# A change to a kernel

A Trainium2 kernel in raw Bass. Each change is traced through the code before it is run; then its result is given, and at the end why.

## The inputs

The reference program's inputs, by name, type and shape:

~~~text
L0_attn_a_x: float32 [8, 1024, 128]
L0_attn_a_Wqkv: float32 [384, 128]
L0_attn_a_bqkv: float32 [384]
L0_attn_a_gq: float32 [128]
L0_attn_a_gk: float32 [128]
L0_attn_a_Wout: float32 [128, 128]
L0_attn_a_bout: float32 [128]
L0_attn_a_gout: float32 [128]
L0_attn_b_time_decay: float32 [128]
L0_attn_b_time_first: float32 [128]
L0_attn_b_time_mix_k: float32 [1, 1, 128]
L0_attn_b_time_mix_v: float32 [1, 1, 128]
L0_attn_b_time_mix_r: float32 [1, 1, 128]
L0_attn_b_Wk: float32 [128, 128]
L0_attn_b_Wv: float32 [128, 128]
L0_attn_b_Wr: float32 [128, 128]
L0_attn_b_Wo: float32 [128, 128]
L0_ffn_Wr: float32 [8, 128]
L0_ffn_br: float32 [8]
L0_ffn_Wl1: float32 [8, 128, 512]
L0_ffn_bl1: float32 [8, 512]
L0_ffn_Wl2: float32 [8, 256, 128]
L0_ffn_bl2: float32 [8, 128]
L0_ffn_biases_N: float32 [8]
~~~

## The kernel

This version passes the check below. Parts that the changes do not touch are left out, as marked.

~~~python
from contextlib import ExitStack
import concourse.bass as bass
from concourse import mybir
F32 = mybir.dt.float32
F32R = mybir.dt.float32r
BF16 = mybir.dt.bfloat16
I32 = mybir.dt.int32
U32 = mybir.dt.uint32
ALU = mybir.AluOpType
ACT = mybir.ActivationFunctionType
AX = mybir.AxisListType
P = 128
BATCH, SEQ, D = 8, 1024, 128
TOKENS = BATCH * SEQ
TPC = 4
CHUNK = TPC * P
HALVES = SEQ // CHUNK
# ... lines 18 to 25 left out
XROWS = XPARTS * P
REGION = TOKENS + XROWS
# ... lines 28 to 41 left out
K_ID, K_TRI, K_BLOCK = 0, P, 2 * P
# ... lines 43 to 49 left out
V_DECAY, V_FIRST, V_MIXK, V_MIXV, V_MIXR = range(5)
def program(nc, x, cosine, sine, consts, w_qkv, w_out, g_qk, g_qk_swapped, g_out, bias_cols, w_router,
            router_rows, w_up, w_down, up_bias, down_bias, channel, w_k, w_v, w_r, w_o, out):
    with ExitStack() as ctx:
        def sb(name, shape, dt=F32):
            return ctx.enter_context(nc.sbuf_tensor(name, shape, dt))
        def sem(name):
            return ctx.enter_context(nc.semaphore(name))
        def sem2(name):
            return [sem(f"{name}{c}") for c in range(HALVES)]
# ... lines 60 to 62 left out
        x3_dram = dram("x3_dram", [TOKENS, D])
# ... lines 64 to 75 left out
        gqks_sb = sb("gqks_sb", [P, 2 * D])
        gout_sb = sb("gout_sb", [P, D])
# ... lines 78 to 83 stand in the diff
        ones_bf = sb("ones_bf", [P, P], BF16)
        tri_bf = sb("tri_bf", [P, P], BF16)
        ones8 = sb("ones8", [P, NE])
        ln_eps = sb("ln_eps", [P, 1])
        rms_eps = sb("rms_eps", [P, 1])
        ch_sb = sb("ch_sb", [P, 5])
        w_sb = sb("w_sb", [P, 1])
        exp_decay = sb("exp_decay", [P, 1])
# ... lines 92 to 95 left out
        wo_sb = sb("wo_sb", [P, D])
        tail_rows = sb("tail_rows", [P, ROW_W])
        ident = k_sb[:, K_ID:K_ID + P]
# ... lines 99 to 106 stand in the diff
        stats = halves("stats", [P, TPC, 6])
        moment = halves("moment", [P, TPC, 2])
        dev = halves("dev", [P, TPC])
        rstd = halves("rstd", [P, TPC])
        shift = halves("shift", [P, TPC])
        shift2 = halves("shift2_", [P, TPC])
        stats2 = halves("stats2_", [P, TPC, 6])
        moment2 = halves("moment2_", [P, TPC, 2])
        dev2 = halves("dev2_", [P, TPC])
        rstd2 = halves("rstd2_", [P, TPC])
        hffn_t = halves("hffn_t", [P, CHUNK])
# ... lines 118 to 121 left out
        rope2 = sb("rope2", [P, TPC, 2 * D])
# ... lines 123 to 176 left out
        result_row = [sb(f"result_row{i}", [P, XPARTS], I32) for i in range(SLOTS)]
        ytile = [sb(f"ytile{i}", [P, XPARTS, D]) for i in range(SLOTS)]
# ... lines 179 to 191 stand in the diff
        qf_t, attn_t = halves("qf_t", [P, CHUNK]), halves("attn_t", [P, CHUNK])
        pair2 = lambda name, shape, dt: [sb(f"{name}{i}", shape, dt) for i in range(2)]
# ... lines 194 to 196 left out
        expo = sb("expo", [P, 4, SEQ])
# ... lines 198 to 204 left out
        tiles4 = lambda a: a.rearrange("p (j n) -> p j n", j=TPC)
        ps_half = [bank[0], bank[1]]
# ... lines 207 to 217 left out
        ps_r = pair(0)
        ps_turn3 = bank[3]
        ps_k, ps_v = pair(4), pair(6)
# ... lines 221 to 224 left out
        x_loaded, xold_loaded, x_stored = sem2("x_loaded"), sem2("xold_loaded"), sem2("x_stored")
        var_ready, dev_ready, h_ready, h_turned, ht_ready = (
            sem2("var_ready"), sem2("dev_ready"), sem2("h_ready"), sem2("h_turned"), sem2("ht_ready"))
# ... lines 228 to 232 left out
        out_ready, outdev_ready, xres_ready = sem2("out_ready"), sem2("outdev_ready"), sem2("xres_ready")
        scale_ready, scale2_ready = sem2("scale_ready"), sem2("scale2_ready")
        var2_ready, dev2_ready, h2_ready, h2_turned, h2t_ready = (
            sem2("var2_ready"), sem2("dev2_ready"), sem2("h2_ready"), sem2("h2_turned"), sem2("h2t_ready"))
        score_ready, member_ready, rank_ready = sem("score_ready"), sem("member_ready"), sem("rank_ready")
        place_ready = sem("place_ready")
        queued = [sem2(f"queued{s}_") for s in range(2)]
        seen_ready, count_ready, tail_ready, tails_queued = (
            sem("seen_ready"), sem("count_ready"), sem("tail_ready"), sem("tails_queued"))
        table_ready, gate_in, gate_exp = sem("table_ready"), sem("gate_in"), sem("gate_exp")
        xtile_in = [sem(f"xtile_in{i}") for i in range(SLOTS)]
        xt_ready, bias_ready = sem("xt_ready"), sem("bias_ready")
        tile_up_in = [sem(f"tile_up_in{i}") for i in range(WSLOTS)]
        xtile_turned, up_ready, silu_ready, gated_ready = (
            sem("xtile_turned"), sem("up_ready"), sem("silu_ready"), sem("gated_ready"))
        y_ready, ytile_ready = sem("y_ready"), sem("ytile_ready")
        y_stored = [sem(f"y_stored{i}") for i in range(SLOTS)]
        results_in, place_taken = sem2("results_in"), sem("place_taken")
# ... lines 251 to 260 stand in the diff
        final_weighted, final_first, final_ready = sem("final_weighted"), sem("final_first"), sem("final_ready")
        block = ctx.enter_context(nc.Block())
        def rows(dram_ap, chunk):
            return dram_ap[bass.ds(chunk * CHUNK, CHUNK), :].rearrange("(j p) d -> p j d", p=P)
        FIRST, SECOND = 0, 1
        PLACE_STEPS = 3
        SCATTERS = 16 * TPC * TOPK
        def queued_by(batches):
            return batches * SCATTERS + 16
# ... lines 270 to 288 left out
        def _(sp):
# ... lines 290 to 303 left out
            def store(c, m, dst, row):
                sp.wait_ge(xres_ready[c], m)
                sp.dma_start(rows(dst, row * HALVES + c), xres[c][:]).then_inc(x_stored[c], 16)
            def tails(f):
                sp.wait_ge(tail_ready, f + 1)
                for e in range(NE):
                    row = sp.value_load(tail_i[0:1, e:e + 1], min_val=0, max_val=NE * REGION - XROWS)
                    sp.dma_start(queue_dram[bass.ds(row, XROWS), :].rearrange("(h p) w -> p h w", p=P),
                                 tail_rows[:, None, :].to_broadcast([P, XPARTS, ROW_W])).then_inc(tails_queued, 16)
# ... lines 313 to 320 stand in the diff
                    row = sp.value_load(tile_row[0:1, bass.ds(t, 1)], min_val=0, max_val=NE * REGION - XROWS)
                    sp.dma_start(xtile[i][:], queue_dram[bass.ds(row, XROWS), :].rearrange("(h p) w -> p h w", p=P)).then_inc(xtile_in[i], 16)
                for t in range(SLOTS):
                    load(t, t)
                def reload(n, i):
                    sp.wait_ge(gated_ready, done(f, n * STEP + i) + GATED_FIRST)
# ... lines 327 to 344 left out
            with sp.Fori(1, BATCH - 1) as m:
                for c in range(HALVES):
                    sp.wait_ge(h_ready[c], m + 1)
                    sp.dma_start(xin[c][:], rows(x, m * HALVES + (HALVES + c))).then_inc(x_loaded[c], 16)
                next_residual(m)
            next_residual(BATCH - 1)
            for c in range(HALVES):
                store(c, BATCH, x1_dram, BATCH - 1)
                sp.wait_ge(x_stored[c], 16 * (BATCH + 1))
                sp.dma_start(xin[c][:], rows(x1_dram, c)).then_inc(x_loaded[c], 16)
            experts(FIRST)
            def load_sums(m):
                for c in range(HALVES):
# ... lines 358 to 372 stand in the diff
            experts(SECOND)
            def load_final(i, chunk):
                load_results(chunk, final_y[i], final_in[i])
            def store_final(i, chunk):
                sp.dma_start(rows(out, chunk), final_out[i][:]).then_inc(out_stored[i], 16)
            for i in range(RING):
                load_final(i, i)
            with sp.Fori(1, CHUNKS // RING) as n:
                for i in range(RING):
                    sp.wait_ge(final_ready, n * RING + (i + 1 - RING))
# ... lines 383 to 390 left out
        def _(pool):
# ... lines 392 to 406 left out
            def scatter(m, s, paced):
                pool.wait_ge(place_ready, m)
                pool.sem_inc(place_taken, 1)
                for c in range(HALVES):
                    for j in range(TPC):
                        if paced and c + j:
                            pace(m, c * TPC + j)
                            pool.sem_inc(place_taken, 1)
                        for k in range(TOPK):
                            at = (c * TPC + j) * TOPK + k
                            nc.gpsimd.indirect_dma_start(
                                queue_dram, bass.IndirectOffsetOnAxis(ap=place_i[s][:, at:at + 1], axis=0),
                                hffn[s][c][:, j, :], None).then_inc(queued[s][c], 16)
# ... lines 420 to 435 left out
            for c in range(HALVES):
                for s in range(2):
                    pool.dma_start(queue_dram[bass.ds((2 * s + c + 1) * REGION - 1, 1), :], tail_rows[0:1, :]).then_inc(queued[s][c], 16)
            for i in range(SLOTS):
                pool.dma_start(result_dram[bass.ds(NO_RESULT + P + i, 1), :], tail_rows[0:1, 0:D]).then_inc(y_stored[i], 16)
            with pool.Fori(0, 2) as n:
                scatter(n * 2 + 1, 1, True)
                scatter(n * 2 + 2, 0, True)
            scatter(5, 1, True)
            scatter(6, 0, False)
# ... lines 446 to 472 stand in the diff
            step = [0]
            def begin():
                act.sem_clear(act_step)
                step[0] = 0
            def settle(ins):
                step[0] += 1
                ins.then_inc(act_step, 1)
                act.wait_ge(act_step, step[0])
# ... lines 481 to 486 stand in the diff
                    last = nc.scalar.activation(dst[c][:, j, 0:D], src[c][:, j, :], ACT.Identity, bias=shift[c][:, j:j + 1], scale=rstd[c][:, j:j + 1])
                last.then_inc(normed[c], 1)
            def copy_turned(c, m, done, src, dst, ready):
                act.wait_ge(done[c], m)
                nc.scalar.activation(dst, src, ACT.Copy).then_inc(ready[c], 1)
            def empty_qkv(m, tiles):
                for tile in tiles:
                    c, j = divmod(tile, TPC)
                    act.wait_ge(qkv_done, m * BT + (tile + 1 - BT))
                    nc.scalar.activation(qkv[c][:, j, 0:3 * D], ps_qkv[j % 2][:, 0:3 * D], ACT.Copy).then_inc(qkv_taken, 1)
# ... lines 497 to 511 left out
            def scale_relu(c, m):
                act.wait_ge(rotated_ready[c], m)
                act.wait_ge(qkrstd_ready[c], m)
                for half, dst, ready in ((1, kf[c], kf_ready[c]), (0, qf[c], qf_ready[c])):
                    for j in range(TPC):
                        last = nc.scalar.activation(dst[:, j, :], rotated[c][:, j, half * D:(half + 1) * D], ACT.Relu,
                                                    scale=qk_rstd[c][:, half, j:j + 1])
# ... lines 519 to 598 left out
            def weight(m):
                nc.scalar.activation(gate[:].rearrange("p (j k) -> p j k", k=TOPK),
                                     gate_all[:, bass.ds(m * BT - BT, BT), :], ACT.Copy).then_inc(gate_taken, 1)
                act.wait_ge(gate_taken, m)
                for c in range(HALVES):
                    act.wait_ge(results_in[c], m * 16)
                    weigh(back_x[c], gate[:, c * TPC * TOPK:(c + 1) * TPC * TOPK], weighted[c])
                act.wait_ge(weighted[HALVES - 1], m)
            def weight_final(n):
                nc.scalar.activation(gate4[:].rearrange("p (j k) -> p j k", k=TOPK),
                                     gate_all[:, bass.ds(n * (RING * TPC) - RING * TPC, RING * TPC), :], ACT.Copy).then_inc(gate_taken, 1)
                act.wait_ge(gate_taken, n + BATCH)
                for i in range(RING):
# ... lines 612 to 662 stand in the diff
                attention(m, m + 1, m + 2)
            attention(BATCH - 1, BATCH, None)
            attention(BATCH, None, None)
            plan(FIRST)
# ... lines 667 to 680 stand in the diff
            with act.Fori(1, CHUNKS // RING + 1) as n:
                weight_final(n)
        @block.tensor
        def _(pe):
# ... lines 685 to 688 left out
            def bias(dst, column, width, stop):
# ... lines 690 to 723 left out
            def turn_for_router(c, m, s):
                pe.wait_ge(h2_ready[c], m)
                turn(ps_half[c], hffn[s][c]).then_inc(h2_turned[c], 1)
            def scores(m):
                for c in range(HALVES):
                    pe.wait_ge(h2t_ready[c], m)
                    for j in range(TPC):
                        last = nc.tensor.matmul(ps_score[:, c * TPC + j, :], hffn_t[c][:, j * P:(j + 1) * P], wrouter_sb[:],
                                                start=True, stop=True)
                last.then_inc(score_ready, 1)
            def ranks(m):
                pe.wait_ge(member_ready, m)
                nc.tensor.matmul(ps_rank, tri_bf[:], member[:], start=True, stop=False)
                for j in range(BT - 1):
                    nc.tensor.matmul(ps_rank[:, j + 1:, :], ones_bf[:],
                                     member[:, j:j + 1, :].to_broadcast([P, BT - 1 - j, NE]), start=False, stop=False)
                nc.tensor.matmul(ps_rank, ones_bf[:], seen[:, None, :].to_broadcast([P, BT, NE]),
                                 start=False, stop=True).then_inc(rank_ready, 1)
# ... lines 742 to 820 left out
            def turn_in(m):
                for c in range(HALVES):
                    pe.wait_ge(h_ready[c], m)
                    if c:
                        pe.wait_ge(ht_ready[0], m)
                    turn(ps_turn3, hmix[c]).then_inc(h_turned[c], 1)
            def project(dst, i, halves=range(HALVES)):
                for c in halves:
                    part = dst[:, c * CHUNK:(c + 1) * CHUNK]
# ... lines 830 to 864 stand in the diff
                turn(ps_turn[c], hmix[c]).then_inc(h_turned[c], 1)
            pe.wait_ge(setup_done, 1)
# ... lines 867 to 870 left out
            with pe.Fori(0, BATCH // 2 - 1) as n:
                attention(n * 2 + 1, n * 2 + 2, n * 2 + 3, 1)
                attention(n * 2 + 2, n * 2 + 3, n * 2 + 4, 0)
            attention(BATCH - 1, BATCH, None, 1)
            attention(BATCH, None, None, 0)
# ... lines 876 to 887 stand in the diff
        def _(dve):
            step = [0]
            def begin():
                dve.sem_clear(dve_step)
                step[0] = 0
            def mark(ins):
                step[0] += 1
                ins.then_inc(dve_step, 1)
                return step[0]
            def need(count):
                dve.wait_ge(dve_step, count)
            def settle(ins):
                need(mark(ins))
# ... lines 901 to 910 left out
            def moments(src, stats, moment, ready):
                counted = []
                for c in both:
                    for j in range(TPC):
                        last = nc.vector.bn_stats(stats[c][:, j, :], src[c][:, j, :])
                    counted.append(mark(last))
                for c in both:
                    need(counted[c])
# ... lines 919 to 936 stand in the diff
                    dve.wait_ge(dev_ready[c], m)
                    inverted.append(mark(nc.vector.reciprocal(rstd[c][:], dev[c][:])))
                for c in both:
                    need(inverted[c])
                    for j in range(TPC):
                        last = nc.vector.tensor_scalar(dst[c][:, j, 0:D], src[c][:, j, :], moment[c][:, j, 0:1], rstd[c][:, j:j + 1],
                                                       ALU.subtract, ALU.mult)
                    last.then_inc(ready[c], 1)
            def normalise_in(m):
                normalise(m, xin, moment, dev_ready, dev, rstd, hmix, h_ready)
            def normalise_for_experts(m, s, before):
# ... lines 948 to 958 stand in the diff
                settle(nc.vector.tensor_tensor(biased[:], score[:], rows_sb[:, None, NE:2 * NE].to_broadcast([P, BT, NE]), ALU.add))
                nc.vector.tensor_copy(score_all[:, bass.ds(at, BT), :], score[:])
                for j in range(BT):
                    last = nc.vector.max(top8[:, j, :], biased[:, j, :])
                settle(last)
# ... lines 964 to 970 left out
                nc.vector.tensor_tensor(member[:], onehot[:, :, 0, :], onehot[:, :, 1, :], ALU.add).then_inc(member_ready, 1)
# ... lines 972 to 974 left out
            def place(m, s):
                dve.wait_ge(rank_ready, m)
                nc.vector.tensor_reduce(seen_new[:], member[:].rearrange("p j e -> p e j"), AX.X, ALU.add)
                nc.vector.tensor_tensor(place8[:], ps_rank, k_sb[:, None, K_REGION:K_REGION + NE].to_broadcast([P, BT, NE]), ALU.add).then_inc(place_step, 1)
                dve.wait_ge(place_step, m * PLACE_STEPS - 2)
                nc.vector.tensor_tensor(seen[:], seen[:], seen_new[:], ALU.add).then_inc(seen_ready, 1)
                nc.vector.tensor_tensor(picked[:], onehot[:], place8[:, :, None, :].to_broadcast([P, BT, TOPK, NE]), ALU.mult).then_inc(place_step, 1)
                dve.wait_ge(place_step, m * PLACE_STEPS - 1)
                nc.vector.tensor_reduce(place_f[:], picked[:], AX.X, ALU.add).then_inc(place_step, 1)
                dve.wait_ge(place_step, m * PLACE_STEPS)
                nc.vector.tensor_copy(place_i[s][:], place_f[:].rearrange("p j k -> p (j k)")).then_inc(place_ready, 1)
            def plan(f):
# ... lines 987 to 1008 left out
                settle(nc.vector.tensor_tensor(row_g, row_f, tile_at[0:1], ALU.add))
                nc.vector.tensor_scalar(tile_row[:], row_g, last_row[0:1, :], None, ALU.min).then_inc(table_ready, 1)
                settle(nc.vector.tensor_reduce(top_all[:], score_all[:], AX.X, ALU.max))
                nc.vector.tensor_tensor(small_a, score_all[:], top_all[:, :, None].to_broadcast([P, TILES, NE]), ALU.subtract).then_inc(gate_in, 1)
# ... lines 1013 to 1018 stand in the diff
                settle(nc.vector.reciprocal(gate_sum[:], gate_sum[:]))
                nc.vector.tensor_tensor(gate_all[:], gate_w[:], gate_sum[:, :, None].to_broadcast([P, TILES, TOPK]), ALU.mult).then_inc(gates_ready, 1)
# ... lines 1021 to 1104 left out
            def attention(done, turned, ahead, s=0, before=0):
# ... lines 1106 to 1111 left out
                if ahead is not None:
                    for c in both:
                        dve.wait_ge(x_loaded[c], ahead * 16)
# ... lines 1115 to 1119 left out
                if turned is not None:
                    dve.wait_ge(vk_ready, turned)
                    nc.vector.tensor_tensor(state[:, 0:D], ps_vk[:, 0:D], k_sb[:, K_BLOCK:K_BLOCK + P], ALU.mult)
                    nc.vector.tensor_scalar(state[:, D:RES_W], k_sb[:, K_HEAD:K_HEAD + HEADS], ps_vk[:, D:D + 1], None, ALU.mult).then_inc(state_ready, 1)
                if ahead is not None:
                    rotate(0, ahead)
                if done is not None:
# ... lines 1127 to 1148 stand in the diff
                nc.vector.tensor_tensor(ev, expo[:, 3, :], ps_v, ALU.mult).then_inc(ev_ready, 1)
            def states(row):
# ... lines 1151 to 1160 stand in the diff
                den_done = mark(nc.vector.tensor_tensor(y_den, expo[:, 0, :], den[:, before], ALU.mult))
                need(num_done)
                nc.vector.tensor_tensor(y_num, y_num, y_b, ALU.add)
# ... lines 1164 to 1195 stand in the diff
            moments(xin, stats, moment, var_ready)
            nc.vector.memset(ones_bf[:], 1.0)
# ... lines 1198 to 1223 left out
            for c in range(HALVES):
                dve.sem_inc(x_stored[c], 16)
# ... lines 1226 to 1235 left out
            attention(BATCH - 1, BATCH, None, 1, BATCH // 2 - 1)
            attention(BATCH, None, None, 0, BATCH // 2 - 1)
# ... lines 1238 to 1253 stand in the diff
            for chunk in range(CHUNKS):
                n, i = divmod(chunk, RING)
# ... lines 1256 to 1264 left out
                nc.vector.tensor_tensor(final_out[i][:], final_out[i][:], y[:, :, 1, :], ALU.add).then_inc(final_ready, 1)
def kernel(**inputs):
# ... lines 1267 to 1284 left out
    part, feature = np.arange(P), np.arange(D)
# ... lines 1286 to 1319 left out
~~~

## The check

Each version is built for the chip and then run in the instruction-level simulator with its race detector on. The run must end, and the outputs must be finite and agree with the reference within bounds. A version can fail by a data race, a semaphore race, a deadlock, NaN or inf, wrong values, a read of memory that it has not written, or a refusal by the build. The simulator fills memory that was never written with NaN and refuses most reads of bytes that still belong to an earlier tile.

## Change 1, to the kernel above

~~~diff
--- before.py
+++ after.py
@@ -78,6 +78,7 @@
         rope_c = sb("rope_c", [P, SEQ // P, 2 * D])
         rope_s = sb("rope_s", [P, SEQ // P, 2 * D])
         bias_sb = sb("bias_sb", [P, B_ALL // P])
+        neg_w, neg_first = sb("neg_w", [P, 1]), sb("neg_first", [P, 1])
         bias_left = sb("bias_left", [P, B_ALL // P])
         bias_parts = sb("bias_parts", [P, 3, B_ALL // P], BF16)
         bias_rows = sb("bias_rows", [P, B_ALL], BF16)
@@ -99,8 +100,8 @@
         halves = lambda name, shape, dt=F32: [sb(f"{name}{c}", shape, dt) for c in range(HALVES)]
         xin = halves("xin", [P, TPC, D])
         xold = halves("xold", [P, TPC, D])
-        xsum = xold
         xmid = halves("xmid", [P, TPC, D])
+        xsum = [xold, xmid]
         xres = halves("xres", [P, TPC, D])
         hmix = halves("hmix", [P, TPC, D])
         hffn = [halves(f"hffn{s}_", [P, TPC, ROW_W]) for s in range(2)]
@@ -179,13 +180,12 @@
         back_x = [qkv[c][:].rearrange("p j n -> p (j n)")[:, 0:TPC * TOPK * D].rearrange("p (m d) -> p m d", d=D) for c in range(HALVES)]
         gate = sb("gate", [P, BT * TOPK])
         gate4 = sb("gate4", [P, RING * TPC * TOPK])
-        final_out = xsum + xmid
+        final_out = xold + xmid
         hseq = sb("hseq", [P, 1 + SEQ])
         top = sb("top", [P, 1 + SEQ])
         y_num, y_den = (rope_c[:, i * TPC:(i + 1) * TPC, :].rearrange("p j n -> p (j n)") for i in range(2))
         y_b, e_r = (rope_s[:, i * TPC:(i + 1) * TPC, :].rearrange("p j n -> p (j n)") for i in range(2))
         gap, ev = (a[:].rearrange("p j n -> p (j n)") for a in rotated)
-        gap_past = rope2[:].rearrange("p j n -> p (j n)")
         rwkv = squares[:].rearrange("p a j n -> p (a j n)")
         hmix_t = halves("hmix_t", [P, CHUNK])
         qf, attn = halves("qf", [P, TPC, D]), halves("attn", [P, TPC, D])
@@ -251,10 +251,10 @@
         gates_ready, gate_taken, weighted, first_added, xsum_ready = (
             sem("gates_ready"), sem("gate_taken"), sem2("weighted"), sem2("first_added"), sem2("xsum_ready"))
         k_ready, v_ready, r_ready = sem("k_ready"), sem("v_ready"), sem("r_ready")
-        past_expo, past_ex, now_expo, gap_ready, now_ex, er_ready = (
-            sem("past_expo"), sem("past_ex"), sem("now_expo"), sem("gap_ready"), sem("now_ex"), sem("er_ready"))
+        past_ex, gap_ready, now_ex, er_ready = sem("past_ex"), sem("gap_ready"), sem("now_ex"), sem("er_ready")
+        clamped, den_ready, root_ready, inverted = sem("clamped"), sem("den_ready"), sem("root_ready"), sem("inverted")
         ev_ready = sem("ev_ready")
-        xold_copied = sem2("xold_copied")
+        summed = sem2("summed")
         rwkv_ready, mixed_ready = sem2("rwkv_ready"), sem2("mixed_ready")
         final_in, out_stored = ([sem(f"{name}{i}") for i in range(RING)] for name in ("final_in", "out_stored"))
         final_x_in = sem("final_x_in")
@@ -313,8 +313,8 @@
             def experts(f):
                 tails(f)
                 for c in range(HALVES):
-                    sp.wait_ge(queued[0][c], queued_by(BATCH // 2 + f * BATCH))
-                    sp.wait_ge(queued[1][c], queued_by(BATCH // 2))
+                    for s in range(2):
+                        sp.wait_ge(queued[s][c], queued_by((f + 1) * BATCH // 2))
                 sp.wait_ge(tails_queued, 16 * NE * (f + 1))
                 sp.wait_ge(table_ready, f + 1)
                 def load(t, i):
@@ -358,15 +358,17 @@
                     sp.wait_ge(xsum_ready[c], m)
                     sp.dma_start(xin[c][:], rows(x1_dram, m * HALVES + c)).then_inc(x_loaded[c], 16)
                     load_results(m * HALVES + c, back_x[c], results_in[c])
+            def store_sums(b):
+                for c in range(HALVES):
+                    store(c, b + BATCH, x3_dram, b - 1)
             load_sums(1)
-            with sp.Fori(BATCH + 1, 2 * BATCH - 1) as m:
-                load_sums(m - (BATCH - 1))
-                for c in range(HALVES):
-                    store(c, m, x3_dram, m - (1 + BATCH))
+            load_sums(2)
+            with sp.Fori(1, BATCH - 2) as b:
+                store_sums(b)
+                load_sums(b + 2)
+            for b in range(BATCH - 2, BATCH + 1):
+                store_sums(b)
             for c in range(HALVES):
-                store(c, 2 * BATCH - 1, x3_dram, BATCH - 2)
-            for c in range(HALVES):
-                store(c, 2 * BATCH, x3_dram, BATCH - 1)
                 sp.wait_ge(x_stored[c], 16 * (2 * BATCH + 1))
             for chunk in range(CHUNKS):
                 sp.dma_start(final_x[chunk], rows(x3_dram, chunk)).then_inc(final_x_in, 16)
@@ -446,27 +448,31 @@
             scatter(7, 1, False)
             scatter(8, 0, False)
             experts(FIRST)
-            def combine(c, m):
-                pool.wait_ge(x_loaded[c], m * 16 + 16 * BATCH)
-                pool.wait_ge(weighted[c], m)
+            def combine(c, b, s):
+                pool.wait_ge(x_loaded[c], b * 16 + 16 * BATCH)
+                pool.wait_ge(weighted[c], b)
                 y = back_x[c].rearrange("p (j k) d -> p j k d", k=TOPK)
-                nc.gpsimd.tensor_tensor(xsum[c][:], xin[c][:], y[:, :, 0, :], ALU.add).then_inc(first_added[c], 1)
-                pool.wait_ge(first_added[c], m)
-                nc.gpsimd.tensor_tensor(xsum[c][:], xsum[c][:], y[:, :, 1, :], ALU.add).then_inc(xsum_ready[c], 1)
-            def next_sums(m):
-                for c in range(HALVES):
-                    pool.wait_ge(xold_copied[c], m)
-                    pool.wait_ge(h_ready[c], m + BATCH)
+                total = xsum[s][c]
+                nc.gpsimd.tensor_tensor(total[:], xin[c][:], y[:, :, 0, :], ALU.add).then_inc(first_added[c], 1)
+                pool.wait_ge(first_added[c], b)
+                nc.gpsimd.tensor_tensor(total[:], total[:], y[:, :, 1, :], ALU.add).then_inc(xsum_ready[c], 1)
+            def sums(b, s):
+                for c in range(HALVES):
+                    pool.wait_ge(summed[c], b - 2)
                     pool.sem_inc(place_taken, 1)
-                    combine(c, m + 1)
-            for c in range(HALVES):
-                combine(c, 1)
-            next_sums(1)
-            with pool.Fori(BATCH + 1, 2 * BATCH - 1) as m:
-                next_sums(m - (BATCH - 1))
-                scatter(m, 0, False)
-            scatter(2 * BATCH - 1, 0, False)
-            scatter(2 * BATCH, 0, False)
+                    combine(c, b, s)
+            for b in (1, 2):
+                for c in range(HALVES):
+                    combine(c, b, b % 2)
+            sums(3, 1)
+            with pool.Fori(0, 2) as n:
+                sums(n * 2 + 4, 0)
+                scatter(n * 2 + (1 + BATCH), 1, False)
+                sums(n * 2 + 5, 1)
+                scatter(n * 2 + (2 + BATCH), 0, False)
+            sums(BATCH, 0)
+            for b in range(BATCH - 3, BATCH + 1):
+                scatter(b + BATCH, b % 2, False)
             experts(SECOND)
         @block.scalar
         def _(act):
@@ -481,6 +487,9 @@
             def deviations(c, m, var, moment, dev, ready):
                 act.wait_ge(var[c], m)
                 nc.scalar.activation(dev[c][:], moment[c][:, :, 1], ACT.Sqrt, bias=ln_eps[:, 0:1]).then_inc(ready[c], 1)
+            def inverse_deviations(c, m, var, moment, rstd, ready):
+                act.wait_ge(var[c], m)
+                nc.scalar.activation(rstd[c][:], moment[c][:, :, 1], ACT.Abs_reciprocal_sqrt, bias=ln_eps[:, 0:1]).then_inc(ready[c], 1)
             def normalise(c, ready, count, src, rstd, shift, dst, normed):
                 act.wait_ge(ready[c], count)
                 for j in range(TPC):
@@ -612,51 +621,72 @@
                     act.wait_ge(final_in[i], n * 16)
                     weigh(final_y[i], gate4[:, i * TPC * TOPK:(i + 1) * TPC * TOPK], final_weighted, 1, TOPK)
                 act.wait_ge(final_weighted, n * RING)
-            def way_in(m):
-                for c in range(HALVES):
-                    deviations(c, m, var_ready, moment, dev, dev_ready)
-                for c in range(HALVES):
-                    normalise(c, scale_ready, m - BATCH, xsum, rstd, shift, hmix, h_ready)
-                for c in range(HALVES):
-                    act.wait_ge(h_turned[c], m)
-                    nc.scalar.activation(hseq[:, 1 + c * CHUNK:1 + (c + 1) * CHUNK], ps_turn3, ACT.Copy).then_inc(ht_ready[c], 1)
-            def keep_sums(m, before):
-                for c in range(HALVES):
-                    act.wait_ge(xsum_ready[c], m)
-                    if before is not None:
-                        act.wait_ge(mixed_ready[c], before)
-                    nc.scalar.activation(xmid[c][:], xsum[c][:], ACT.Copy).then_inc(xold_copied[c], 1)
-            def exponentials(m):
-                act.wait_ge(past_expo, m)
-                nc.scalar.activation(expo[:, 2:4, :], expo[:, 2:4, :], ACT.Exp).then_inc(past_ex, 1)
-                act.wait_ge(now_expo, m)
-                nc.scalar.activation(expo[:, 0, :], gap, ACT.Relu)
-                nc.scalar.activation(expo[:, 1, :], gap, ACT.Relu, scale=-1.0).then_inc(gap_ready, 1)
-                act.wait_ge(gap_ready, m)
+            def normalise_in(b, s):
+                for c in range(HALVES):
+                    inverse_deviations(c, b + BATCH, var_ready, moment, rstd, dev_ready)
+                for c in range(HALVES):
+                    normalise(c, scale_ready, b, xsum[s], rstd, shift, hmix, h_ready)
+            def sequence(c, b):
+                act.wait_ge(h_turned[c], b + BATCH)
+                nc.scalar.activation(hseq[:, 1 + c * CHUNK:1 + (c + 1) * CHUNK], ps_turn3, ACT.Copy).then_inc(ht_ready[c], 1)
+            def clamp_past(b):
+                act.wait_ge(gap_ready, b)
+                nc.scalar.activation(expo[:, 2, :], gap, ACT.Relu, bias=neg_w[:, 0:1])
+                nc.scalar.activation(expo[:, 3, :], gap, ACT.Relu, bias=w_sb[:, 0:1], scale=-1.0).then_inc(clamped, 1)
+            def exponentials(b):
+                act.wait_ge(clamped, b * 2 - 1)
+                nc.scalar.activation(expo[:, 2:4, :], expo[:, 2:4, :], ACT.Exp, scale=-1.0).then_inc(past_ex, 1)
+                nc.scalar.activation(expo[:, 0, :], gap, ACT.Relu, bias=ch_sb[:, V_FIRST:V_FIRST + 1])
+                nc.scalar.activation(expo[:, 1, :], gap, ACT.Relu, bias=neg_first[:, 0:1], scale=-1.0).then_inc(clamped, 1)
+                act.wait_ge(clamped, b * 2)
                 nc.scalar.activation(expo[:, 0:2, :], expo[:, 0:2, :], ACT.Exp, scale=-1.0).then_inc(now_ex, 1)
-                act.wait_ge(r_ready, m)
+                act.wait_ge(r_ready, b)
                 nc.scalar.activation(e_r, ps_r, ACT.Exp, scale=-1.0).then_inc(er_ready, 1)
-            def mixing(m, ahead, weighed):
-                both = range(HALVES)
+            def invert(b):
+                act.wait_ge(den_ready, b)
+                for c in range(HALVES):
+                    part = y_den[:, c * CHUNK:(c + 1) * CHUNK]
+                    nc.scalar.activation(part, part, ACT.Abs_reciprocal_sqrt).then_inc(root_ready, 1)
+                for c in range(HALVES):
+                    part = y_den[:, c * CHUNK:(c + 1) * CHUNK]
+                    act.wait_ge(root_ready, b * HALVES + (c + 1 - HALVES))
+                    nc.scalar.activation(part, part, ACT.Square).then_inc(inverted, 1)
+            def normalise_routed(c, b, s, before):
+                act.wait_ge(queued[s][c], queued_by(before))
+                normalise(c, scale2_ready, b, xres, rstd2, shift2, hffn[s], h2_ready)
+            def route(b, s, before, between):
+                for c in range(HALVES):
+                    between(c)
+                    normalise_routed(c, b, s, before)
+                for c in range(HALVES):
+                    copy_turned(c, b + BATCH, h2_turned, ps_half[c], hffn_t[c][:], h2t_ready)
+            def deviations_routed(b):
+                for c in range(HALVES):
+                    inverse_deviations(c, b + BATCH, var2_ready, moment2, rstd2, dev2_ready)
+            def mixing(b, s, before, routed=True, ahead=True, weighed=True):
+                def next_sequence(c):
+                    if ahead:
+                        sequence(c, b + 1)
+                if routed:
+                    deviations_routed(b - 1)
                 if ahead:
-                    way_in(m + 1)
+                    normalise_in(b + 1, 1 - s)
+                if routed:
+                    route(b - 1, 1 - s, before, next_sequence)
+                else:
+                    for c in range(HALVES):
+                        next_sequence(c)
+                invert(b)
                 if weighed:
-                    weight(m - (BATCH - 2))
-                for c in both:
-                    act.wait_ge(mixed_ready[c], m - BATCH)
-                    act.wait_ge(x_stored[c], m * 16)
+                    weight(b + 2)
+                if ahead:
+                    clamp_past(b + 1)
+                for c in range(HALVES):
+                    act.wait_ge(mixed_ready[c], b)
+                    act.wait_ge(x_stored[c], (b + BATCH) * 16)
                     nc.scalar.activation(xres[c][:], tiles4(ps_half[c]), ACT.Copy).then_inc(xres_ready[c], 1)
                 if ahead:
-                    keep_sums(m - (BATCH - 1), m - BATCH)
-                for c in both:
-                    deviations(c, m, var2_ready, moment2, dev2, dev2_ready)
-                for c in both:
-                    act.wait_ge(queued[0][c], queued_by(m - (1 + BATCH // 2)))
-                    normalise(c, scale2_ready, m - BATCH, xres, rstd2, shift2, hffn[0], h2_ready)
-                for c in both:
-                    copy_turned(c, m, h2_turned, ps_half[c], hffn_t[c][:], h2t_ready)
-                if ahead:
-                    exponentials(m - (BATCH - 1))
+                    exponentials(b + 1)
             attention(None, None, 1)
             attention(None, 1, 2)
             with act.Fori(1, BATCH - 1) as m:
@@ -667,14 +697,21 @@
             experts(FIRST)
             act.wait_ge(gates_ready, 1)
             weight(1)
-            way_in(BATCH + 1)
-            keep_sums(1, None)
+            normalise_in(1, 1)
+            for c in range(HALVES):
+                sequence(c, 1)
             weight(2)
+            clamp_past(1)
             exponentials(1)
-            with act.Fori(BATCH + 1, 2 * BATCH - 1) as m:
-                mixing(m, True, True)
-            mixing(2 * BATCH - 1, True, False)
-            mixing(2 * BATCH, False, False)
+            mixing(1, 1, None, routed=False)
+            with act.Fori(0, 2) as n:
+                mixing(n * 2 + 2, 0, n + BATCH // 2)
+                mixing(n * 2 + 3, 1, n + BATCH // 2)
+            mixing(6, 0, 6)
+            mixing(7, 1, 6, weighed=False)
+            mixing(8, 0, 7, ahead=False, weighed=False)
+            deviations_routed(8)
+            route(8, 0, 7, lambda c: None)
             plan(SECOND)
             experts(SECOND)
             act.wait_ge(gates_ready, 2)
@@ -830,35 +867,42 @@
                     nc.tensor.matmul(part, wnow_sb[:, i, :], hseq[:, 1 + c * CHUNK:1 + (c + 1) * CHUNK], start=True, stop=False)
                     last = nc.tensor.matmul(part, wpast_sb[:, i, :], hseq[:, c * CHUNK:(c + 1) * CHUNK], start=False, stop=True)
                 return last
-            def mix_keys(m):
-                for c in range(HALVES):
-                    pe.wait_ge(ht_ready[c], m)
-                project(ps_k, 0).then_inc(k_ready, 1)
-            def mixing(m, ahead):
+            def keys(c, b):
+                pe.wait_ge(ht_ready[c], b + BATCH)
+                return project(ps_k, 0, (c,))
+            def mixing(b, s, routed=True, ahead=True):
                 both = range(HALVES)
-                pe.wait_ge(er_ready, m - BATCH)
-                for c in both:
-                    pe.wait_ge(xold_copied[c], m - BATCH)
-                    nc.tensor.matmul(ps_half[c], ident, xmid[c][:].rearrange("p j d -> p (j d)"), start=True, stop=False)
                 if ahead:
-                    turn_in(m + 1)
-                    mix_keys(m + 1)
-                for c in both:
-                    pe.wait_ge(rwkv_ready[c], m - BATCH)
+                    turn_in(b + (1 + BATCH))
+                    keys(0, b + 1)
+                pe.wait_ge(er_ready, b)
+                if routed:
+                    turn_for_router(0, b + (BATCH - 1), 1 - s)
+                if ahead:
+                    keys(1, b + 1).then_inc(k_ready, 1)
+                if routed:
+                    turn_for_router(1, b + (BATCH - 1), 1 - s)
+                    scores(b + (BATCH - 1))
+                for c in both:
+                    pe.wait_ge(xsum_ready[c], b)
+                    nc.tensor.matmul(ps_half[c], ident, xsum[s][c][:].rearrange("p j d -> p (j d)"),
+                                     start=True, stop=False).then_inc(summed[c], 1)
+                for c in both:
+                    pe.wait_ge(rwkv_ready[c], b)
                     for j in range(TPC):
                         tile = slice(c * CHUNK + j * P, c * CHUNK + (j + 1) * P)
-                        done = nc.tensor.matmul(tiles4(ps_half[c])[:, j, :], rwkv[:, tile], wo_sb[:], start=False, stop=(j == TPC - 1))
-                    done.then_inc(mixed_ready[c], 1)
+                        last = nc.tensor.matmul(tiles4(ps_half[c])[:, j, :], rwkv[:, tile], wo_sb[:], start=False, stop=(j == TPC - 1))
+                    last.then_inc(mixed_ready[c], 1)
                 if ahead:
-                    project(ps_v, 1).then_inc(v_ready, 1)
-                for c in both:
-                    turn_for_router(c, m, 0)
-                scores(m)
+                    project(ps_v, 1, (0,))
+                if routed:
+                    ranks(b + (BATCH - 1))
                 if ahead:
-                    project(ps_r, 2, (0,))
-                ranks(m)
-                if ahead:
-                    project(ps_r, 2, (1,)).then_inc(r_ready, 1)
+                    project(ps_v, 1, (1,)).then_inc(v_ready, 1)
+                    for c in both:
+                        pe.wait_ge(xres_ready[c], b + BATCH)
+                        last = project(ps_r, 2, (c,))
+                    last.then_inc(r_ready, 1)
             pe.wait_ge(consts_in, 16 * len(FIRST_USED))
             for c in range(HALVES):
                 pe.wait_ge(h_ready[c], 1)
@@ -876,12 +920,21 @@
             plan(FIRST)
             experts(FIRST)
             turn_in(BATCH + 1)
-            mix_keys(BATCH + 1)
+            keys(0, 1)
+            keys(1, 1).then_inc(k_ready, 1)
             project(ps_v, 1).then_inc(v_ready, 1)
             project(ps_r, 2).then_inc(r_ready, 1)
-            with pe.Fori(BATCH + 1, 2 * BATCH) as m:
-                mixing(m, True)
-            mixing(2 * BATCH, False)
+            mixing(1, 1, routed=False)
+            with pe.Fori(0, 2) as n:
+                mixing(n * 2 + 2, 0)
+                mixing(n * 2 + 3, 1)
+            mixing(6, 0)
+            mixing(7, 1)
+            mixing(8, 0, ahead=False)
+            for c in range(HALVES):
+                turn_for_router(c, 2 * BATCH, 0)
+            scores(2 * BATCH)
+            ranks(2 * BATCH)
             plan(SECOND)
             experts(SECOND)
         @block.vector
@@ -919,18 +972,14 @@
                     for j in range(TPC):
                         last = nc.vector.bn_aggr(moment[c][:, j, :], stats[c][:, j, :])
                     last.then_inc(ready[c], 1)
-            def scales(m, moment, dev_ready, dev, rstd, shift, ready):
-                inverted = []
+            def scales(m, moment, dev_ready, rstd, shift, ready):
                 for c in both:
                     dve.wait_ge(dev_ready[c], m)
-                    inverted.append(mark(nc.vector.reciprocal(rstd[c][:], dev[c][:])))
-                for c in both:
-                    need(inverted[c])
                     nc.vector.scalar_tensor_tensor(shift[c][:], moment[c][:, :, 0], -1.0, rstd[c][:], ALU.mult, ALU.mult).then_inc(ready[c], 1)
             def scales_in(m):
-                scales(m, moment, dev_ready, dev, rstd, shift, scale_ready)
+                scales(m, moment, dev_ready, rstd, shift, scale_ready)
             def scales_for_experts(m):
-                scales(m, moment2, dev2_ready, dev2, rstd2, shift2, scale2_ready)
+                scales(m, moment2, dev2_ready, rstd2, shift2, scale2_ready)
             def normalise(m, src, moment, dev_ready, dev, rstd, dst, ready):
                 inverted = []
                 for c in both:
@@ -948,11 +997,11 @@
                 for c in both:
                     dve.wait_ge(queued[s][c], queued_by(before))
                 normalise(m, xres, moment2, dev2_ready, dev2, rstd2, hffn[s], h2_ready)
-            def choose(m, f, s):
+            def choose(m, f, s, before=0):
                 at = m * BT - (1 + f * BATCH) * BT
                 for c in both:
                     if f == SECOND:
-                        dve.wait_ge(queued[0][c], queued_by(m - (1 + BATCH // 2)))
+                        dve.wait_ge(queued[s][c], queued_by(before))
                     nc.vector.tensor_copy(hffn[s][c][:, :, D], k_sb[:, bass.ds(at + (K_TOKEN + c * TPC), TPC)])
                 dve.wait_ge(score_ready, m)
                 settle(nc.vector.tensor_tensor(score[:], ps_score, rows_sb[:, None, 0:NE].to_broadcast([P, BT, NE]), ALU.add))
@@ -1013,6 +1062,8 @@
                 dve.wait_ge(gate_exp, f + 1)
                 if f == FIRST:
                     nc.vector.tensor_scalar(w_sb[:], exp_decay[:], -1.0, None, ALU.mult)
+                    nc.vector.tensor_copy(neg_w[:], exp_decay[:])
+                    nc.vector.tensor_scalar(neg_first[:], ch_sb[:, V_FIRST:V_FIRST + 1], -1.0, None, ALU.mult)
                 settle(nc.vector.tensor_tensor(big, onehot_all[:], small_a[:, :, None, :].to_broadcast([P, TILES, TOPK, NE]), ALU.mult))
                 settle(nc.vector.tensor_reduce(gate_w[:], big, AX.X, ALU.add))
                 settle(nc.vector.tensor_tensor(gate_sum[:], gate_w[:, :, 0], gate_w[:, :, 1], ALU.add))
@@ -1127,22 +1178,17 @@
                     choose(done, FIRST, s)
                     begin()
                     place(done, s)
-            def way_in_moments(m):
-                for c in both:
-                    dve.wait_ge(xsum_ready[c], m - BATCH)
-                moments(xsum, stats, moment, var_ready)
+            def way_in_moments(b, s):
+                for c in both:
+                    dve.wait_ge(xsum_ready[c], b)
+                moments(xsum[s], stats, moment, var_ready)
             before, after = slice(0, SEQ), slice(1, 1 + SEQ)
             def maxima(row):
                 dve.wait_ge(k_ready, row)
                 return mark(nc.vector.tensor_tensor_scan(top[:, after], w_sb[:].to_broadcast([P, SEQ]), ps_k, top[:, 0:1], ALU.add, ALU.max))
-            def exponents(row, scanned):
+            def gaps(row, scanned):
                 need(scanned)
-                settle(nc.vector.scalar_tensor_tensor(gap_past, top[:, before], w_sb[:, 0:1], ps_k, ALU.add, ALU.subtract))
-                nc.vector.tensor_scalar(expo[:, 2, :], gap_past, 0.0, None, ALU.min)
-                nc.vector.tensor_scalar(expo[:, 3, :], gap_past, -1.0, 0.0, ALU.mult, ALU.min).then_inc(past_expo, 1)
-                nc.vector.scalar_tensor_tensor(gap, ps_k, ch_sb[:, V_FIRST:V_FIRST + 1], top[:, before],
-                                               ALU.add, ALU.subtract).then_inc(now_expo, 1)
-                dve.wait_ge(now_expo, row)
+                nc.vector.tensor_tensor(gap, ps_k, top[:, before], ALU.subtract).then_inc(gap_ready, 1)
             def weighted_values(row):
                 dve.wait_ge(past_ex, row)
                 dve.wait_ge(v_ready, row)
@@ -1151,10 +1197,9 @@
                 dve.wait_ge(ev_ready, row)
                 return (mark(nc.vector.tensor_tensor_scan(num[:, after], expo[:, 2, :], ev, num[:, 0:1], ALU.mult, ALU.add)),
                         mark(nc.vector.tensor_tensor_scan(den[:, after], expo[:, 2, :], expo[:, 3, :], den[:, 0:1], ALU.mult, ALU.add)))
-            def own_values(row):
+            def outputs(row, num_done, den_done):
                 dve.wait_ge(now_ex, row)
                 nc.vector.tensor_tensor(y_b, expo[:, 1, :], ps_v, ALU.mult)
-            def outputs(row, num_done, den_done):
                 need(num_done)
                 num_done = mark(nc.vector.tensor_tensor(y_num, expo[:, 0, :], num[:, before], ALU.mult))
                 need(den_done)
@@ -1164,32 +1209,35 @@
                 need(den_done)
                 settle(nc.vector.tensor_tensor(y_den, y_den, expo[:, 1, :], ALU.add))
                 dve.wait_ge(er_ready, row)
-                settle(nc.vector.scalar_tensor_tensor(y_den, e_r, 1.0, y_den, ALU.add, ALU.mult))
+                nc.vector.scalar_tensor_tensor(y_den, e_r, 1.0, y_den, ALU.add, ALU.mult).then_inc(den_ready, 1)
+            def divided(row):
                 for c in both:
                     part = slice(c * CHUNK, (c + 1) * CHUNK)
-                    settle(nc.vector.reciprocal(y_den[:, part], y_den[:, part]))
+                    dve.wait_ge(inverted, row * HALVES + (c + 1 - HALVES))
                     nc.vector.tensor_tensor(rwkv[:, part], y_num[:, part], y_den[:, part], ALU.mult).then_inc(rwkv_ready[c], 1)
-            def mixing(m, ahead, two_ahead):
-                scans = states(m - BATCH)
-                own_values(m - BATCH)
+            def mixing(b, s, before, routed=True, ahead=True, two_ahead=True):
+                begin()
+                weighted_values(b)
+                scans = states(b)
+                if routed:
+                    scales_for_experts(b + (BATCH - 1))
                 if ahead:
-                    scales_in(m + 1)
-                outputs(m - BATCH, *scans)
+                    scales_in(b + (1 + BATCH))
+                outputs(b, *scans)
                 if ahead:
-                    scanned = maxima(m - (BATCH - 1))
-                for c in both:
-                    dve.wait_ge(xres_ready[c], m)
+                    scanned = maxima(b + 1)
+                divided(b)
+                if ahead:
+                    gaps(b + 1, scanned)
+                if routed:
+                    choose(b + (BATCH - 1), SECOND, 1 - s, before)
+                for c in both:
+                    dve.wait_ge(xres_ready[c], b + BATCH)
                 moments(xres, stats2, moment2, var2_ready)
-                scales_for_experts(m)
-                if ahead:
-                    exponents(m - (BATCH - 1), scanned)
+                if routed:
+                    place(b + (BATCH - 1), 1 - s)
                 if two_ahead:
-                    way_in_moments(m + 2)
-                choose(m, SECOND, 0)
-                begin()
-                if ahead:
-                    weighted_values(m - (BATCH - 1))
-                place(m, 0)
+                    way_in_moments(b + 2, s)
             begin()
             for c in both:
                 dve.wait_ge(x_loaded[c], 16)
@@ -1238,16 +1286,21 @@
             plan(FIRST)
             experts(FIRST)
             begin()
-            way_in_moments(BATCH + 1)
+            way_in_moments(1, 1)
             scales_in(BATCH + 1)
-            exponents(1, maxima(1))
-            way_in_moments(BATCH + 2)
+            gaps(1, maxima(1))
+            way_in_moments(2, 0)
+            mixing(1, 1, None, routed=False)
+            with dve.Fori(0, 2) as n:
+                mixing(n * 2 + 2, 0, n + BATCH // 2)
+                mixing(n * 2 + 3, 1, n + BATCH // 2)
+            mixing(6, 0, 6)
+            mixing(7, 1, 6, two_ahead=False)
+            mixing(8, 0, 7, ahead=False, two_ahead=False)
             begin()
-            weighted_values(1)
-            with dve.Fori(BATCH + 1, 2 * BATCH - 1) as m:
-                mixing(m, True, True)
-            mixing(2 * BATCH - 1, True, False)
-            mixing(2 * BATCH, False, False)
+            scales_for_experts(2 * BATCH)
+            choose(2 * BATCH, SECOND, 0, 7)
+            place(2 * BATCH, 0)
             plan(SECOND)
             experts(SECOND)
             dve.wait_ge(final_x_in, 16 * CHUNKS)
~~~

### Trace

1. Hunks in order.
 - `neg_w`, `neg_first`: two new [P,1] tiles.
 - `xsum = [xold, xmid]`: two slots; `final_out = xold + xmid` names the same buffers as before; `gap_past` goes.
 - Semaphores: `past_expo`, `now_expo`, `xold_copied` out; `clamped`, `den_ready`, `root_ready`, `inverted`, `summed` in; `gap_ready` now comes from VectorE.
 - SP: `experts` queue counts, `store_sums`, new load order.
 - Pool: `combine`, `sums`, scatters alternating `place_i`/`hffn` slots.
 - ACT: `inverse_deviations`, `clamp_past`, `invert`, routing of batch b-1 inside `mixing(b)`.
 - PE: `keys`, reordered `mixing`, banks 0 and 1 shared by `ps_half` and `ps_r`.
 - DVE: `scales` without reciprocal, `gaps`, `divided`, `neg_*` writes in `plan`, reordered `mixing`.

2. SP and Pool counts. `load_sums(1)`, `load_sums(2)`, then b=1..5 load 3..7: seven loads after the preload of x1, so `x_loaded` reaches 16*16, and `combine(8)` waits 8*16+128=256. The first load of results stands in lines left out and is not touched. Stores run b=1..8; with the initial `dve.sem_inc(x_stored[c], 16)` and eight earlier stores the last value is 16*17, as the wait asks. In `mixing(b)` ACT waits `x_stored >= (b+8)*16`, that is store b-1; SP issues it before `load_sums(b+1)`.

3. Can `weight(b+2)` deadlock? It needs results row b+2, from `load_sums(b+1)`, which waits `xsum_ready >= b+1`. For b=1 that is combine(2), ahead of the loop. For b=3 it is `sums(4,0)`, needing `summed` 2 (PE mixing(2)) and `weighted` 4 (ACT mixing(2)). For b=6 it is `sums(7,1)`: `summed` 5, `weighted` 7, both from mixing(5), behind scatter(11), whose place came in DVE mixing(4). No cycle. Weights total 2 + mixings 1..6 = 8, as `gate_taken >= n + BATCH` expects.

4. `xsum` slots. Pool writes b=1 to slot 1, 2 to 0, 3 to 1; `mixing(1, 1)`, `mixing(2, 0)` agree. The old guard `h_ready` on ACT's read is gone. Does `summed >= b-2` cover ACT and DVE? The identity matmul stands behind `pe.wait_ge(er_ready, b)`; ACT's `er_ready` b follows its `normalise_in(b)`, which itself waited on `var_ready` and `scale_ready` of DVE. Thus `summed` b-2 carries all three readers. DVE's `way_in_moments(b + 2, s)` waits `xsum_ready`; the same parity picks the right slot.

5. `queued` values. First phase gives 4 batches per slot. mixing(2) routes 1 in slot 1 with before 0+4=4; mixing(3) routes 2 in slot 0 with 4. mixing(4) routes 3 in slot 1 with 5, meaning scatter(9) done. mixing(5): 5, scatter(10). mixing(6) and (7): 6, scatters 11 and 12. mixing(8): 7, scatter 13; tail: slot 0, 7, scatter 14. scatter(13) stands behind `sums(8)`, which needs only mixing(6). Could a later scatter fill an earlier count? scatter(13) needs `place(13)` in DVE mixing(6), after `choose` there has waited 6. The final counts are 8 per slot, as `queued_by((f + 1) * BATCH // 2)` gives for f=1. `place_i[s]` and `hffn[s]` are rewritten only after these waits.

6. PSUM banks 0 and 1. `turn_for_router(0, ...)` overwrites `ps_r` of batch b: closed by `pe.wait_ge(er_ready, b)`. The identity matmul overwrites the turned rows: `scores` has waited `h2t_ready` for both halves. Its `start=True` opens the group and the four `wo_sb` matmuls add with `start=False`; nothing else writes these banks in between, since `project(ps_v...)` and `ranks` come after them. `project(ps_r, 2, (c,))` waits `xres_ready[c]`, so ACT has emptied that bank. The Trainium skill's PSUM page says any two engines on one bank and quadrant collide; each reader here is separated by a semaphore.

7. `ps_k` and `ps_v`. `keys(0, b+1)` follows `h_ready` of b+1, which ACT gives after `clamp_past(b)`, that waited `gap_ready` b; `maxima(b)` was waited for before the gap. So DVE is done with `ps_k`. `ps_v` is overwritten after `rwkv_ready[c]` b, after `ev` and `y_b`. Bank 3: `if c:` waits `ht_ready[0]`, and the previous `keys(1)` waited `ht_ready[1]`. `hseq` is rewritten by ACT only after its own wait on `r_ready` b.

8. Exponents. gap = k - top. Old past value was top + w - k = w - gap; `expo 2` = relu(gap - w) with `neg_w` = exp_decay = -w, then Exp with scale -1: equals exp(min(w-gap,0)). `expo 3` = relu(w - gap). Now side: relu(gap + first) and relu(-gap - first). The algebra matches. `clamped`: 2b-1 after `clamp_past`, 2b after the second pair, as waited. `neg_w`, `neg_first` are written in `plan(FIRST)`, long before `gap_ready` 1.

9. Reuse of `expo`, `gap`, `e_r`. `clamp_past(b+1)` writes expo 2:4 after `gap_ready` b+1; DVE has waited for both scans by then in `outputs(b)`. Expo 0:2 and `e_r` of b+1 follow `invert(b)`, which waited `den_ready`, the last op of `outputs(b)`. `gaps(b+1)` overwrites `gap` after `now_ex` b. All ordered.

10. `invert`: 1/y = (1/sqrt|y|)^2, and y_den is a positive sum times 1+e_r, so the absolute value is harmless. In-place steps wait `root_ready` at 2b-1 and 2b; DVE waits `inverted` likewise. Skill warnings name `Rsqrt` and `Reciprocal` as inaccurate; of this function the Trainium skill does not say. Finite error seems small.

11. Statistics. ACT writes `rstd` after its own normalise of the batch before, which waited `scale_ready`, so DVE's read of the old `rstd` is over. `shift` is rewritten after `dev_ready` of b+1, after ACT's reads. `moment2` is rewritten after `dev2_ready`. `xres` is rewritten by ACT after its own routed normalise, `var2_ready` and the store.

12. Progress of one mixing(b), middle trip b=4. ACT `deviations_routed(3)` has var2 from DVE mixing(3); `normalise_in(5)` gets `scale_ready` 5 after DVE passes `past_ex` 4 and `v_ready` 4. PE turns half 0, ACT sequences it, PE turns half 1, both proceed. `scores` feeds `choose`; `den_ready` feeds `invert`; `rwkv_ready` feeds PE; `member_ready` comes before DVE's wait on `xres_ready`, and `ranks` feeds `place`. Last trip b=8 drops the ahead parts consistently on each engine, then scales, choose, ranks and place for batch 8 match.

13. `dve_step`: `begin()` clears it after every mark was waited: `scanned` in `gaps`, scans in `outputs`, `counted` in `moments`. The in-place `choose` settles follow on.

14. Weighing: no fault found. Remaining doubts are the net two extra semaphores against a total not printed, and the function name. Riskiest new access is Pool overwriting `xsum[s]`, closed by `pool.wait_ge(summed[c], b - 2)` with `pe.wait_ge(er_ready, b)`. The forecast is a pass.

Verdict before the run: it passes the check (chance of passing: 83 in 100).

### Result

The version passed the check. It also gave the right result on a Trainium2 chip.

## Why change 1 passed

A near version deadlocked:

~~~text
DeadlockException: Deadlock detected!
simulate(): machine quiescent with 15 timeline(s) still parked — deadlock:
  The program has branches, so an instruction said to be still to come may never run.
  Core 0: SP is stuck at I-957 (EventSemaphore, just before kernel.py:321): queued0_0 (Sem178) is 1040 and must be >= 1552. Everything found on this core that adds to it has run; PL I-2426 (DMACopy, kernel.py:419) is the last in program order.
  Core 0: ACT is stuck at I-3872 (Activation, kernel.py:578): xtile_turned (Sem201) is 72 and must be >= 73. PE I-6074 (Matmult, kernel.py:828) would add 1, but comes 1 instruction after I-6073, where PE is stuck; 23 more instructions would add to it.
[cut]
~~~

From that version to this one:

~~~diff
--- before.py
+++ after.py
@@ -314,6 +314,6 @@
                 tails(f)
                 for c in range(HALVES):
-                    sp.wait_ge(queued[0][c], queued_by(BATCH // 2 + f * BATCH))
-                    sp.wait_ge(queued[1][c], queued_by(BATCH // 2))
+                    for s in range(2):
+                        sp.wait_ge(queued[s][c], queued_by((f + 1) * BATCH // 2))
                 sp.wait_ge(tails_queued, 16 * NE * (f + 1))
                 sp.wait_ge(table_ready, f + 1)
~~~

Batch routing now alternates slots: `scatter(n * 2 + (1 + BATCH), 1, False)`, then slot 0, and the tail uses `b % 2`. In the second phase slot 1 gets scatters 9, 11, 13, 15 and slot 0 gets 10, 12, 14, 16, four each, on top of four each from the first phase.

The place most easily broken is the SP wait in `experts(SECOND)`. `SCATTERS` makes 128 per batch with the message's numbers, so 8 batches give 8*128+16 = 1040, which is what `queued_by((f + 1) * BATCH // 2)` asks at f=1.

The near version kept `queued_by(BATCH // 2 + f * BATCH)` for slot 0: 12*128+16 = 1552. Its message says `queued0_0` is 1040, must be >= 1552, and everything that adds to it has run. ACT's wait on `xtile_turned` at 72 is likely downstream, since SP never reaches the tile loads.

In the kernel before the change that constant was right, because all eight second-phase scatters used slot 0: 4+8 = 12. The near version's slot 1 wait, 4*128+16 = 528, would not have covered that slot's second-phase scatters; not run.

The rule, that a wait must not exceed the sum of its increments, follows from the code and is shown by the message.

The trace in hindsight. The forecast was right. Step 5 decided it: it counted the alternating scatters and closed with 8 per slot against `queued_by((f + 1) * BATCH // 2)`, the line the near version lacked. The recount agrees with steps 2 to 5: `x_loaded` 256, last `x_stored` 16*17, eight weights, `before` values 4, 4, 5, 5, 6, 6, 7, 7. Step 6's claim that nothing else writes banks 0 and 1 in between holds by PE's program order: no other matmul stands between the identity matmuls and the `wo_sb` matmuls, so the bank definitions of `ps_rank` and `ps_score`, which are left out, do not matter to it. Step 10's "Finite error seems small" was a guess. The pass settles it within the check's bounds, and the chip run gave the right result. It also settles step 14's doubts on the two extra semaphores and the function name.

To carry over. When a change spreads work over double-buffered slots that have their own semaphores, recount each slot's total increments and compare them with every later wait on that slot, including waits in shared helpers used by both phases.
